# A change to a kernel

A Trainium2 kernel in raw Bass. Each change is traced through the code before it is run; then its result is given, and at the end why.

## The inputs

From the reference program:

~~~python
kernel_name = 'mk_xattn_ffn_d1_seqx_r8_850fe9'
~~~

The reference program's inputs, by name, type and shape:

~~~text
x: float32 [32, 64, 128]
ctx_1024: float32 [32, 64, 128]
mask_BxS2_ff1: float32 [32, 64]
L0_xattn_Wq: float32 [8, 128, 128]
L0_xattn_Wk: float32 [8, 128, 128]
L0_xattn_Wv: float32 [8, 128, 128]
L0_xattn_Wo: float32 [1024, 128]
L0_xattn_W1: float32 [128, 256]
L0_xattn_b1: float32 [256]
L0_xattn_W2: float32 [256, 128]
L0_xattn_b2: float32 [128]
L0_xattn_gamma: float32 [2]
L0_xattn_beta: float32 [2]
L0_ffn_router_w: float32 [16, 128]
L0_ffn_bias: float32 [16]
L0_ffn_gate_w: float32 [16, 128, 128]
L0_ffn_up_w: float32 [16, 128, 128]
L0_ffn_down_w: float32 [16, 128, 128]
L0_ffn_sh_gate_w: float32 [128, 256]
L0_ffn_sh_up_w: float32 [128, 256]
L0_ffn_sh_down_w: float32 [256, 128]
~~~

## The kernel

This version passes the check below. Parts that the changes do not touch are left out, as marked.

~~~python
from contextlib import ExitStack
import concourse.bass as bass
import concourse.mybir as mybir
import numpy as np
F32 = mybir.dt.float32
F32R = mybir.dt.float32r
ALU = mybir.AluOpType
ACT = mybir.ActivationFunctionType
AX = mybir.AxisListType
P = 128
NB, SEQ = 32, 64
T = NB * SEQ
NT = T // P
CH = 4
TPC = NT // CH
CW = T // CH
BPC = NB // CH
NH = 8
HP = NH // 2
NF = 2
NSH = 2
NE = 16
NX = NSH + NE
NG, EPG = 4, 4
TOPK = 4
MARK, TAKEN = 3.0e38, -3.0e38
ROUTE_SCALE = 2.5
BIG = 1.0e30
EPS_IN, EPS_ATTN = 1e-5, 1e-14
SRING = 3
LAG = 4
STEPS = 2 * CH
FEW = 2 * STEPS
def build(nc, x, ctx_in, mask, wq, wk, wv, wo, w1, b1, w2, b2, gamma, beta,
          router_w, bias, gate_w, up_w, down_w, sh_gate, sh_up, sh_down, out):
    es = ExitStack()
    with es:
        es.enter_context(nc.allow_non_contiguous_dma(reason="two small vectors"))
        def sb(name, shape, dt=F32):
            return es.enter_context(nc.sbuf_tensor(name, shape, dt))
        def sem(name):
            return es.enter_context(nc.semaphore(name))
        x_all = sb("x_all", [P, NT, P])
        ctx_all = sb("ctx_all", [P, NT, P])
# ... lines 45 to 54 left out
        wv_in, wo_in = wvo_in[:, 0], wvo_in[:, 1]
        w1_in = sb("w1_in", [P, NF * P])
        w2_in = sb("w2_in", [P, NF, P])
        w_exp = sb("w_exp", [P, NX, 3 * P])
        ident = sb("ident", [P, P])
        neg_half = sb("neg_half", [P, TPC])
        wT = sb("wT", [P, 3, NH, P])
        qk_hi, qk_lo = sb("qk_hi", [P, NH, P], F32R), sb("qk_lo", [P, NH, P], F32R)
        vo_hi, vo_lo = sb("vo_hi", [P, NH * P], F32R), sb("vo_lo", [P, NH * P], F32R)
        ctx_now = sb("ctx_now", [P, TPC, P])
        xnT_hi, xnT_lo = sb("xnT_hi", [P, CW], F32R), sb("xnT_lo", [P, CW], F32R)
        cT_hi, cT_lo = sb("cT_hi", [P, CW], F32R), sb("cT_lo", [P, CW], F32R)
        cT_m = sb("cT_m", [P, CW + SEQ])
        q_T = sb("q_T", [P, BPC, NH, SEQ])
        v_o = [sb(f"v_o{i}", [P, NH, P]) for i in range(2)]
        sc_m = [sb(f"sc_m{i}", [P, 2, HP, SEQ]) for i in range(SRING)]
        prob = [sb(f"prob{i}", [P, HP, 2, SEQ]) for i in range(2)]
        nmax = [sb(f"nmax{i}", [P, 2 * HP]) for i in range(SRING)]
        esum = [sb(f"esum{i}", [P, 2 * HP]) for i in range(SRING)]
# ... lines 74 to 99 left out
        act_hi = [w[:].rearrange("p h k -> p (h k)")[:, i * CW:(i + 1) * CW] for w in (qk_hi, qk_lo) for i in range(2)]
        act_lo = [w[:, i * CW:(i + 1) * CW] for w in (vo_hi, vo_lo) for i in range(2)]
        comb_dram = nc.dram_tensor("comb_dram", [2, P, P], F32, kind="Internal").ap()
        BATCH = [(0, NT // 2), (NT // 2, NT // 2)]
# ... lines 104 to 114 left out
                def take(width):
                    nonlocal at
                    at += n * width
                    return room[:, at - n * width:at].rearrange("p (t e) -> p t e", e=width)
# ... lines 119 to 124 left out
        bank = [es.enter_context(nc.psum_tensor(f"bank{i}", [P, CW], F32)) for i in range(8)]
# ... lines 126 to 130 left out
        ld_x0, ld_x, ld_c0, ld_c = sem("ld_x0"), sem("ld_x"), sem("ld_c0"), sem("ld_c")
# ... lines 132 to 139 left out
        wT_done = [sem(f"wT_done{i}") for i in range(3)]
        fold_done = sem("fold_done")
        fold_hi, fold_lo = sem("fold_hi"), sem("fold_lo")
        stat_ready = [sem(f"stat_ready{i}") for i in range(4)]
        mean_var_ready = [sem(f"mean_var_ready{i}") for i in range(4)]
        var_ready = [sem(f"var_ready{i}") for i in range(4)]
        rstd_step = [sem(f"rstd_step{i}") for i in range(4)]
        rstd_ready = [sem(f"rstd_ready{i}") for i in range(4)]
        norm_ready = [sem(f"norm_ready{i}") for i in range(4)]
        ctx_now_ready, b2_beta_ready, x2_ready = sem("ctx_now_ready"), sem("b2_beta_ready"), sem("x2_ready")
        work_full = [sem(f"work_full{i}") for i in range(3)]
        work_free = [sem(f"work_free{i}") for i in range(3)]
        xnT_hi_ready, xnT_ready = sem("xnT_hi_ready"), sem("xnT_ready")
        cT_hi_ready, cT_lo_ready, cT_m_ready = sem("cT_hi_ready"), sem("cT_lo_ready"), sem("cT_m_ready")
        sc_full, sc_taken, max_ready = sem("sc_full"), sem("sc_taken"), sem("max_ready")
        sub_ready, exp_ready, sum_ready, rsum_ready = sem("sub_ready"), sem("exp_ready"), sem("sum_ready"), sem("rsum_ready")
        prob_ready, t_full, prob_T_ready = sem("prob_ready"), sem("t_full"), sem("prob_T_ready")
        av_full, y_ready = sem("av_full"), sem("y_ready")
        post_full, post_free = sem("post_full"), sem("post_free")
# ... lines 159 to 168 left out
        act_hi_ready, act_lo_ready = sem("act_hi_ready"), sem("act_lo_ready")
        acc_copied = [sem(f"acc_copied{i}") for i in range(CH)]
        out_turned, out_ready, stored = sem("out_turned"), sem("out_ready"), sem("stored")
        fold_bank = [bank[6], bank[7], bank[3], bank[4]]
        USES = 2 + NH + 2 * TPC
        per_slot = USES // 3
        assert USES % 3 == 0
        QUERY, VALUE = 2, 2 + NH
        def nth_use(c, k):
            return c * per_slot + (k // 3 + 1)
        FIRST = [(0, 0), (0, 1), (1, 0), (1, 1), (2, 0), (2, 1), (3, 0), (3, 1),
                 (0, 2), (1, 2), (0, 3), (1, 3), (2, 2), (2, 3), (3, 2), (3, 3)]
        LATER = [(i, c) for i in range(2) for c in range(CH)]
        def early(j):
            return isinstance(j, int) and j == 0
        def weighted(n):
            return not (isinstance(n, int) and n < FEW and FIRST[n][0] < NSH)
        def weighed_count(n):
            return n + 1 - (sum(not weighted(m) for m in range(n + 1)) if isinstance(n, int) else NSH * CH)
        POSTS = 4
        def post_count(c, k):
            return c * POSTS + k
# ... lines 191 to 197 left out
        def _(sp):
            sp.dma_start(x_all[:, 0:TPC, :], x_t[:, 0:TPC, :]).then_inc(ld_x0, 16)
            sp.dma_start(wv_in, wv.rearrange("h d v -> d h v")).then_inc(ld_wv, 16)
            sp.dma_start(ctx_all[:, 0:TPC, :], c_t[:, 0:TPC, :]).then_inc(ld_c0, 16)
            sp.dma_start(wo_in, wo.rearrange("(h v) d -> v h d", v=P)).then_inc(ld_wo, 16)
            sp.dma_start(mask_row[:], mask.rearrange("b s -> (b s)").partition_broadcast(P)).then_inc(ld_mask, 16)
            sp.dma_start(small_in[0:NE, :], router_w).then_inc(ld_small, 16)
            sp.dma_start(small_in[NE:NE + NF, :], b1.rearrange("(j f) -> j f", f=P)).then_inc(ld_small, 16)
            sp.dma_start(x_all[:, TPC:, :], x_t[:, TPC:, :]).then_inc(ld_x, 16)
            sp.dma_start(ctx_all[:, TPC:, :], c_t[:, TPC:, :]).then_inc(ld_c, 16)
            sp.dma_start(gam[:], gamma.partition_broadcast(P)).then_inc(ld_vec, 16)
            sp.dma_start(bet[:], beta.partition_broadcast(P)).then_inc(ld_vec, 16)
            sp.dma_start(b2_row[:], b2.partition_broadcast(P)).then_inc(ld_vec, 16)
            sp.dma_start(bias_row[:], bias.partition_broadcast(P)).then_inc(ld_vec, 16)
            sp.dma_start(w1_in[:], w1).then_inc(ld_ffn, 16)
            sp.dma_start(w2_in[:], w2.rearrange("(j f) d -> f j d", f=P)).then_inc(ld_ffn, 16)
            for i, w in enumerate((sh_gate, sh_up)):
                sp.dma_start(w_exp[:, 0:NSH, i * P:(i + 1) * P], w.rearrange("d (e f) -> d e f", f=P)).then_inc(ld_exp, 16)
            sp.dma_start(w_exp[:, 0:NSH, 2 * P:], sh_down.rearrange("(e f) d -> f e d", f=P)).then_inc(ld_exp, 16)
            sp.dma_start(w_exp[:, NSH:, 0:P], gate_w.rearrange("e d f -> d e f")).then_inc(ld_exp, 16)
            sp.dma_start(w_exp[:, NSH:, P:2 * P], up_w.rearrange("e d f -> d e f")).then_inc(ld_exp, 16)
            sp.dma_start(w_exp[:, NSH:, 2 * P:], down_w.rearrange("e f d -> f e d")).then_inc(ld_exp, 16)
            rows = comb_dram.rearrange("a n p -> (a n) p")
            by_expert = comb_dram.rearrange("a (t e) p -> e (a t) p", e=NE)
            def to_all(e, t0, tn):
                return by_expert[bass.ds(e, 1), t0:t0 + tn].rearrange("e t p -> (e t) p").partition_broadcast(P)
            for b, (t0, tn) in enumerate(BATCH):
                sp.wait_ge(comb_T_ready, b + 1)
                sp.dma_start(rows[t0 * NE:(t0 + tn) * NE], comb_T[0:tn * NE, b, :]).then_inc(comb_stored, 16)
                sp.wait_ge(comb_stored, 16 * (b + 1))
                for i in range(2):
                    sp.dma_start(comb[i][:, t0 * P:(t0 + tn) * P].rearrange("p (t n) -> p t n", n=P),
                                 to_all(i, t0, tn)).then_inc(comb_loaded[i], 16)
            def load_combine(j, i, used):
                sp.wait_ge(weighed_ready, used)
                sp.dma_start(comb[i].rearrange("p (t n) -> p t n", n=P),
                             to_all(j * 2 + (i - NSH), 0, NT)).then_inc(comb_loaded[i], 16)
            for i in range(2):
                load_combine(2, i, weighed_count(FIRST.index((2 + i, CH - 1))))
            with sp.Fori(3, NX // 2) as j:
                load_combine(j, 0, weighed_count(j * STEPS - CH - 1))
                load_combine(j, 1, weighed_count(j * STEPS - 1))
            for c in range(CH):
                sp.wait_ge(out_ready, c + 1)
                sp.dma_start(out_t[:, c * TPC:(c + 1) * TPC, :],
                             x2[:, c * TPC:(c + 1) * TPC, :]).then_inc(stored, 16)
            sp.wait_ge(stored, 16 * CH)
        @block.gpsimd
        def _(pool):
            def inverse_root(n, c):
                pool.wait_ge(var_ready[n], c + 1)
                if n in (1, 2):
                    pool.tensor_tensor(rstd[n][:], var_eps[n][:], neg_half[:], ALU.pow).then_inc(rstd_step[n], 1)
                    pool.wait_ge(rstd_step[n], c + 1)
                    pool.tensor_scalar(rstd_g[n][:], rstd[n][:], gam[:, n - 1:n], None,
                                       ALU.mult).then_inc(rstd_ready[n], 1)
                else:
                    pool.tensor_tensor(rstd[n][:], var_eps[n][:], neg_half[:], ALU.pow).then_inc(rstd_ready[n], 1)
            def subtract_max(c, p):
                i = (c * TPC + p) % SRING
                pool.wait_ge(max_ready, c * TPC + (p + 1))
                pool.tensor_tensor(sc_m[i][:], sc_m[i][:],
                                   nmax[i][:].rearrange("p (b h) -> p b h", h=HP).unsqueeze(3)
                                   .to_broadcast([P, 2, HP, SEQ]), ALU.add).then_inc(sub_ready, 1)
            def normalise_probs(c, p):
                i = (c * TPC + p) % SRING
                pool.wait_ge(rsum_ready, c * TPC + (p + 1))
                if not (c == 0 and p < 2):
                    pool.wait_ge(t_full, c * TPC + (p - 1))
                pool.tensor_tensor(prob[p % 2][:].rearrange("p h b t -> p b h t"), sc_m[i][:],
                                   rsum[i][:].rearrange("p (b h) -> p b h", h=HP).unsqueeze(3)
                                   .to_broadcast([P, 2, HP, SEQ]), ALU.mult).then_inc(prob_ready, 1)
            def add_b2(c):
                pool.wait_ge(norm_ready[1], c + 1)
                if c:
                    pool.wait_ge(norm_ready[2], c)
                pool.tensor_tensor(x1_b2[:], x1[:], b2_beta[:].unsqueeze(1).to_broadcast([P, TPC, P]),
                                   ALU.add).then_inc(x1_b2_ready, 1)
            def add_beta(c):
                pool.wait_ge(norm_ready[0], c + 1)
                now = x_all[:, c * TPC:(c + 1) * TPC, :]
                pool.tensor_scalar(now, now, bet[:, 1:2], None, ALU.add).then_inc(x_beta_ready, 1)
            pool.memset(ident[:], 1.0).then_inc(const_step, 1)
            pool.wait_ge(const_step, 1)
            pool.affine_select(out=ident[:], in_=ident[:], compare_op=ALU.is_equal, fill=0.0, base=0,
# ... lines 283 to 295 left out
            pool.wait_ge(ld_vec, 64)
            pool.tensor_scalar(b2_beta[:], b2_row[:], bet[:, 0:1], None, ALU.add).then_inc(b2_beta_ready, 1)
            pool.wait_ge(b2_beta_ready, 1)
            def split_lo(part, e, slot):
                a, b = (0, 2 * P) if part == "gu" else (2 * P, 3 * P)
                hi, lo = (gu_hi_ready, gu_lo_ready) if part == "gu" else (dn_hi_ready, dn_lo_ready)
                pool.wait_ge(hi, e + 1)
                pool.tensor_tensor(we_lo[slot][:, a:b], w_exp[:, bass.ds(e, 1), a:b].rearrange("p e n -> p (e n)"),
                                   we_hi[slot][:, a:b].bitcast(F32), ALU.subtract).then_inc(lo, 1)
            for c in range(CH + 1):
                now, last, before = c < CH, c >= 1, c >= 2
                if last:
                    normalise_probs(c - 1, 3)
                if before:
                    inverse_root(2, c - 2)
                if last:
                    add_beta(c - 1)
                if before and now:
                    for part in ("gu", "dn"):
                        split_lo(part, c - 2, c - 2)
                if c == CH:
                    for e in (2, 3):
                        for part in ("gu", "dn"):
                            split_lo(part, e, e)
                if before and now:
                    inverse_root(3, c - 2)
                if now:
                    subtract_max(c, 0)
                if last:
                    inverse_root(1, c - 1)
                if not now:
                    break
                subtract_max(c, 1)
# ... lines 329 to 337 left out
            def weigh(j, k):
                n = j * STEPS + k
                i, c = (FIRST if early(j) else LATER)[k]
                pool.wait_ge(s_u_ready, n + 1)
                pool.wait_ge(act_lo_ready, n - 1)
                if early(j):
                    i -= NSH
                    if c in (0, CH // 2):
                        pool.wait_ge(comb_loaded[i], 16 if c == 0 else 32)
                elif c == 0:
                    pool.wait_ge(comb_loaded[i], j * 16 + 16)
                pool.tensor_tensor(act[k % 2], s_u[k % 2], comb[i][:, c * CW:(c + 1) * CW], ALU.mult).then_inc(weighed_ready, 1)
            def experts(j, last):
                for k in range(STEPS):
                    if k == 0:
                        split_lo("gu", j * 2 + 1, 1)
                    if k == 3:
                        split_lo("dn", j * 2, 0)
                    if k == 4 and not last:
                        split_lo("gu", j * 2 + 2, 0)
                    if k == 5:
                        split_lo("dn", j * 2 + 1, 1)
                    weigh(j, k)
            add_b2(CH - 1)
            inverse_root(3, CH - 2)
            for k in range(FEW):
                if weighted(k):
                    weigh(0, k)
                if k == 5:
                    inverse_root(2, CH - 1)
                if k == 6:
                    inverse_root(3, CH - 1)
                if 8 <= k < 12:
                    pool.wait_ge(act_lo_ready, k)
                    pool.wait_ge(act_hi_ready, k + 1)
                    pool.tensor_tensor(act_lo[k % 4], act[k % 2], act_hi[k % 4].bitcast(F32),
                                       ALU.subtract).then_inc(act_lo_ready, 1)
                if k == 13:
                    split_lo("gu", 4, 0)
            with pool.Fori(2, NX // 2 - 1) as j:
                experts(j, False)
            experts(NX // 2 - 1, True)
        @block.scalar
        def _(a):
            a.dma_start(wqk_in[:, 0], wq.rearrange("h d k -> d h k")).then_inc(ld_wq, 16)
            a.dma_start(wqk_in[:, 1], wk.rearrange("h d k -> d h k")).then_inc(ld_wk, 16)
            def copy_ctx(c):
                if c:
                    a.wait_ge(work_full[1], nth_use(c - 1, 1))
                a.copy(ctx_now[:], ctx_all[:, bass.ts(c, TPC), :]).then_inc(ctx_now_ready, 1)
            def xnT_high(c):
                a.wait_ge(work_full[0], nth_use(c, 0))
                if c:
                    a.wait_ge(work_full[(VALUE - 1) % 3], nth_use(c - 1, VALUE - 1))
                a.copy(xnT_hi[:], work[0][:]).then_inc(xnT_hi_ready, 1)
            def cT_high(c):
                a.wait_ge(work_full[1], nth_use(c, 1))
                if c:
                    a.wait_ge(work_full[(USES - 1) % 3], nth_use(c - 1, USES - 1))
                a.copy(cT_hi[:], work[1][:]).then_inc(cT_hi_ready, 1)
            def query(c, h):
                k = QUERY + h
                a.wait_ge(work_full[k % 3], nth_use(c, k))
                if h == 0 and c:
                    a.wait_ge(sc_full, c * TPC)
                a.copy(q_T[:, :, h, :], work[k % 3][:].rearrange("p (b s) -> p b s", s=SEQ)
                       ).then_inc(work_free[k % 3], 1)
            def value(c, p):
                if not (c == 0 and p < 2):
                    a.wait_ge(av_full, c * TPC + (p - 1))
                for j in range(2):
                    k = VALUE + 2 * p + j
                    a.wait_ge(work_full[k % 3], nth_use(c, k))
                    a.copy(v_o[p % 2][:, j * HP:(j + 1) * HP, :].rearrange("p h d -> p (h d)"),
                           work[k % 3][:]).then_inc(work_free[k % 3], 1)
            def exponent(c, p):
                a.wait_ge(sub_ready, c * TPC + (p + 1))
                i = (c * TPC + p) % SRING
                a.activation(sc_m[i][:], sc_m[i][:], ACT.Exp).then_inc(exp_ready, 1)
            def spread(c, p):
                a.wait_ge(t_full, c * TPC + (p + 1))
                if not (c == 0 and p < 2):
                    a.wait_ge(av_full, c * TPC + (p - 1))
                for s in range(2):
                    rows = slice(s * SEQ, (s + 1) * SEQ)
                    last = a.copy(prob_T[p % 2][rows, :, s, :],
                                  t_bank[rows, :].rearrange("p (h s) -> p h s", s=SEQ))
                last.then_inc(prob_T_ready, 1)
            def turn_x1(c):
                a.wait_ge(post_full, c * POSTS + 1)
                a.activation(x1_T[:], post_bank[:], ACT.Identity, bias=bet[:, 0:1]).then_inc(post_free, 1)
            def hidden(c, j):
                a.wait_ge(post_full, c * POSTS + (2 + j))
                a.activation(hid[:, j, :], post_bank[:], ACT.Relu,
                             bias=small_T[:, NE + j:NE + j + 1]).then_inc(post_free, 1)
            def xm_high(c):
                a.wait_ge(xm_full, c + 1)
                if c:
                    a.wait_ge(mT_lo_ready, c)
                    a.wait_ge(logits_full, c)
                a.copy(xm_T[:], xm_bank[c][:]).then_inc(xm_T_ready, 1)
                a.wait_ge(xm_T_ready, c + 1)
                a.copy(mT_hi[:, bass.ts(c, CW)], xm_T[:]).then_inc(mT_hi_ready, 1)
            def fold_high(i):
                a.wait_ge(fold_done, i + 1)
                hi, half = (qk_hi, qk_hi, vo_hi, vo_hi)[i], i % 2
                dst = hi[:, half * HP:(half + 1) * HP, :].rearrange("p h d -> p (h d)") if i < 2 else \
                    hi[:, half * CW:(half + 1) * CW]
                a.copy(dst, fold_bank[i][:]).then_inc(fold_hi, 1)
            def router_sigmoid(b):
                t0, tn = BATCH[b]
                a.wait_ge(logits_ready, (t0 + tn) // TPC)
                if b == 0:
                    a.activation(scratch[b].score, logits[:, t0:t0 + tn, :], ACT.Exp, scale=-1.0).then_inc(sigmoid_ready, 1)
                else:
                    a.activation(scratch[b].score, logits[:, t0:t0 + tn, :], ACT.Sigmoid).then_inc(sigmoid_ready, 1)
            def split_hi(part, e, slot):
                a0, b0 = (0, 2 * P) if part == "gu" else (2 * P, 3 * P)
                hi = gu_hi_ready if part == "gu" else dn_hi_ready
                a.copy(we_hi[slot][:, a0:b0],
                       w_exp[:, bass.ds(e, 1), a0:b0].rearrange("p e n -> p (e n)")).then_inc(hi, 1)
            for i in range(3):
                a.wait_ge(w_turned, 2 * i + 1)
                a.copy(wT[:, i, 0:HP, :].rearrange("p h d -> p (h d)"), bank[2 * i][:]).then_inc(wT_done[i], 1)
                if i == 1:
                    a.wait_ge(ld_c0, 16)
                    copy_ctx(0)
            for i in range(2):
                fold_high(i)
            for c in range(CH + 1):
                now, last, before = c < CH, c >= 1, c >= 2
                if last:
                    spread(c - 1, 2)
                if now:
                    xnT_high(c)
                    cT_high(c)
                if c == 0:
# ... lines 475 to 477 left out
                    a.wait_ge(small_zero, 1)
                    a.copy(small_T[:, 0:NE + NF], t_bank[:, 0:NE + NF]).then_inc(small_done, 1)
                    a.wait_ge(small_done, 1)
                    a.wait_ge(zero_done, 1)
# ... lines 482 to 505 left out
                exponent(c, 2)
                if last:
                    hidden(c - 1, 0)
                value(c, 2)
                if last:
                    hidden(c - 1, 1)
                spread(c, 1)
                exponent(c, 3)
                value(c, 3)
                if c + 1 < CH:
                    if c == 0:
                        a.wait_ge(ld_c, 16)
                    copy_ctx(c + 1)
                if c:
                    if c == 1:
                        a.wait_ge(ld_exp, 6 * 16)
                    for part in ("gu", "dn"):
                        split_hi(part, c - 1, c - 1)
            def gate(j, k):
                n = j * STEPS + k
                a.wait_ge(h_full, n + 1)
                if not (early(j) and k < 2):
                    a.wait_ge(s_u_ready, n - 1)
                a.activation(silu[k % 2], h_bank[k % 2][:], ACT.Silu).then_inc(silu_ready, 1)
            def act_high(j, k):
                n = j * STEPS + k
                if weighted(n):
                    a.wait_ge(weighed_ready, weighed_count(n))
                else:
                    a.wait_ge(s_u_ready, n + 1)
                if not (early(j) and k < 4):
                    a.wait_ge(down_full, n - 3)
                a.copy(act_hi[k % 4], act[k % 2]).then_inc(act_hi_ready, 1)
            def experts(j, last):
                for k in range(STEPS):
# ... lines 541 to 551 left out
                        split_hi("dn", j * 2 + 1, 1)
                    gate(j, k)
                    act_high(j, k - 1)
            for k in range(FEW):
                gate(0, k)
                if k == 2:
                    turn_x1(CH - 1)
                if k == 3:
                    hidden(CH - 1, 0)
                if k == 4:
                    hidden(CH - 1, 1)
                if k == 9:
                    xm_high(CH - 1)
                    router_sigmoid(1)
                if 1 <= k <= 12:
                    act_high(0, k - 1)
                if k == 5:
                    xm_high(CH - 2)
                if k == 14:
                    act_high(0, 12)
                    a.wait_ge(u_full, FIRST.index((0, CH - 1)) + 1)
                    split_hi("gu", 4, 0)
                if k == 15:
                    act_high(0, 13)
# ... lines 576 to 580 left out
            for c in range(0, CH, 2):
                a.wait_ge(down_full, NX * CH - CH + c + 1)
                a.copy(q_flat[:, c * CW:(c + 1) * CW], acc[c][:]).then_inc(acc_copied[c], 1)
        @block.vector
        def _(v):
            def statistics(n, c, src):
                for t in range(TPC):
                    last = v.bn_stats(stat[n][:, t, :], src[:, t, :])
                last.then_inc(stat_ready[n], 1)
                v.wait_ge(stat_ready[n], c + 1)
                for t in range(TPC):
                    last = v.bn_aggr(mean_var[n][:, t, :], stat[n][:, t, :])
                last.then_inc(mean_var_ready[n], 1)
                v.wait_ge(mean_var_ready[n], c + 1)
                v.tensor_scalar(var_eps[n][:], mean_var[n][:, :, 1], EPS_ATTN if n in (1, 2) else EPS_IN, None,
                                ALU.add).then_inc(var_ready[n], 1)
            def normalise(n, c, src):
                v.wait_ge(rstd_ready[n], c + 1)
                by = rstd_g if n in (1, 2) else rstd
                for t in range(TPC):
                    last = v.tensor_scalar(cen[n][:, t, :], src[:, t, :], mean_var[n][:, t, 0:1], by[n][:, t:t + 1],
                                           ALU.subtract, ALU.mult)
                last.then_inc(norm_ready[n], 1)
            def tokens(t, c):
                return t[:, c * TPC:(c + 1) * TPC, :]
            def residual(c):
                normalise(2, c, z)
                v.wait_ge(norm_ready[2], c + 1)
                v.wait_ge(x_beta_ready, c + 1)
                v.tensor_tensor(tokens(x2, c), ffn_n[:], tokens(x_beta, c), ALU.add).then_inc(x2_ready, 1)
                v.wait_ge(x2_ready, c + 1)
            def xnT_low(c):
                v.wait_ge(xnT_hi_ready, c + 1)
                v.tensor_tensor(xnT_lo[:], work[0][:], xnT_hi[:].bitcast(F32), ALU.subtract).then_inc(work_free[0], 1)
# ... lines 615 to 623 left out
            def query(c, h):
                k = QUERY + h
                v.wait_ge(work_full[k % 3], nth_use(c, k))
                v.tensor_copy(q_T[:, :, h, :], work[k % 3][:].rearrange("p (b s) -> p b s", s=SEQ)
                              ).then_inc(work_free[k % 3], 1)
# ... lines 629 to 650 left out
            def add_ctx(c, p):
                v.wait_ge(av_full, c * TPC + (p + 1))
                tile = y[:, bass.ds(c * TPC + p, 1), :].rearrange("p o d -> p (o d)")
                v.tensor_tensor(tile, av_bank[:, 0:P], tile, ALU.add).then_inc(y_ready, 1)
            def add_ffn(c):
                v.wait_ge(post_full, c * POSTS + 4)
                v.wait_ge(x1_b2_ready, c + 1)
                v.tensor_tensor(z[:], post_bank[:].rearrange("p (t d) -> p t d", d=P), x1_b2[:],
                                ALU.add).then_inc(post_free, 1)
                v.wait_ge(post_free, post_count(c, 4))
            def xm_low(c):
                v.wait_ge(mT_hi_ready, c + 1)
                v.tensor_tensor(mT_lo[:, bass.ts(c, CW)], xm_T[:], mT_hi[:, bass.ts(c, CW)].bitcast(F32),
                                ALU.subtract).then_inc(mT_lo_ready, 1)
            def take_logits(c):
                v.wait_ge(logits_full, c + 1)
                v.tensor_copy(logits[:, bass.ts(c, TPC), :],
                              xm_bank[c][:].rearrange("p (t n) -> p t n", n=P)[:, :, 0:NE]).then_inc(logits_ready, 1)
            def fold_low(i):
                v.wait_ge(fold_hi, i + 1)
                half = i % 2
                dst, src = (w[:, half * HP:(half + 1) * HP, :].rearrange("p h d -> p (h d)") if i < 2 else
                            w[:, half * CW:(half + 1) * CW] for w in ((qk_lo, qk_hi) if i < 2 else (vo_lo, vo_hi)))
                v.tensor_tensor(dst, fold_bank[i][:], src.bitcast(F32), ALU.subtract).then_inc(fold_lo, 1)
# ... lines 675 to 687 left out
            def done(ins):
                steps[0] += 1
                ins.then_inc(route_step, 1)
                v.wait_ge(route_step, steps[0])
            def by_token(t, b, n):
                t0, tn = BATCH[b]
                return t[:, t0:t0 + tn].unsqueeze(2).to_broadcast([P, tn, n])
            def bias_scores(b):
                r = scratch[b]
                v.wait_ge(sigmoid_ready, b + 1)
                if b == 0:
                    done(v.tensor_scalar(r.m_tmp, r.score, 1.0, None, ALU.add))
                    done(v.reciprocal(r.score, r.m_tmp))
                v.memset(r.choice[:, :, NE:], MARK)
                done(v.tensor_tensor(r.biased, r.score, bias_row[:].unsqueeze(1).to_broadcast([P, r.n, NE]), ALU.add))
            def group_scores(b):
                r = scratch[b]
                s4 = r.biased.rearrange("p t (g n) -> p t g n", n=EPG)
                v.tensor_tensor(r.pair_sum[:, :, :, 0:3], s4[:, :, :, 0:3], s4[:, :, :, 1:4], ALU.add)
                v.tensor_tensor(r.pair_sum[:, :, :, 3:5], s4[:, :, :, 0:2], s4[:, :, :, 2:4], ALU.add)
                done(v.tensor_tensor(r.pair_sum[:, :, :, 5:6], s4[:, :, :, 0:1], s4[:, :, :, 3:4], ALU.add))
                done(v.tensor_reduce(r.g_score, r.pair_sum, AX.X, ALU.max))
            def keep_groups(b):
                r = scratch[b]
                mine = r.g_score.unsqueeze(3).to_broadcast([P, r.n, NG, NG])
                other = r.g_score.unsqueeze(2).to_broadcast([P, r.n, NG, NG])
                before = lower[:].unsqueeze(1).to_broadcast([P, r.n, NG, NG])
                if b == 0:
                    v.wait_ge(const_step, 4)
                v.tensor_tensor(r.gg_a, other, mine, ALU.is_gt)
                done(v.tensor_tensor(r.gg_b, other, mine, ALU.is_equal))
                done(v.tensor_tensor(r.gg_b, r.gg_b, before, ALU.mult))
                done(v.tensor_tensor(r.gg_a, r.gg_a, r.gg_b, ALU.add))
                done(v.tensor_reduce(r.g_rank, r.gg_a, AX.X, ALU.add))
                drop = r.g_rank.unsqueeze(3).to_broadcast([P, r.n, NG, EPG])
                less = r.g_less.unsqueeze(3).to_broadcast([P, r.n, NG, EPG])
                v.tensor_scalar(r.g_less, r.g_rank, 1.5, -1.0, ALU.is_gt, ALU.mult)
                done(v.scalar_tensor_tensor(r.m_tmp.rearrange("p t (g n) -> p t g n", n=EPG), drop, 1.5,
                                            r.biased.rearrange("p t (g n) -> p t g n", n=EPG), ALU.is_lt, ALU.mult))
                done(v.tensor_tensor(r.choice[:, :, 0:NE].rearrange("p t (g n) -> p t g n", n=EPG),
                                     r.m_tmp.rearrange("p t (g n) -> p t g n", n=EPG), less, ALU.add))
            def keep_experts(b):
                r = scratch[b]
                t0, tn = BATCH[b]
                for t in range(tn):
                    last = v.max(top8[:, t0 + t, :], r.choice[:, t, 0:NE])
                done(last)
                done(v.memset(top8[:, t0:t0 + tn, TOPK:], MARK))
                for t in range(tn):
                    last = v.match_replace(r.taken[:, t, :], top8[:, t0 + t, :], r.choice[:, t, :], TAKEN)
                done(last)
            def combine(b):
                r = scratch[b]
                t0, tn = BATCH[b]
                total = w_sum[:, t0:t0 + tn]
                done(v.scalar_tensor_tensor(r.kept_score, r.taken[:, :, 0:NE], TAKEN, r.score,
                                            ALU.is_equal, ALU.mult))
                done(v.tensor_reduce(total, r.kept_score, AX.X, ALU.add))
                done(v.tensor_scalar(total, total, 1e-20, None, ALU.add))
                done(v.reciprocal(w_inv[:, t0:t0 + tn], total))
                v.scalar_tensor_tensor(comb_w[:, t0:t0 + tn, :], r.kept_score, ROUTE_SCALE, by_token(w_inv, b, NE),
                                       ALU.mult, ALU.mult).then_inc(route_done, 1)
            def take_combine(b):
                rows = BATCH[b][1] * NE
                v.wait_ge(comb_turned, b + 1)
                v.tensor_copy(comb_T[0:rows, b, :], comb_bank[b][0:rows, 0:P]).then_inc(comb_T_ready, 1)
            for c in range(CH + 1):
# ... lines 755 to 799 left out
                if c == 0:
                    v.wait_ge(ld_x, 16)
                    v.wait_ge(ld_c, 16)
                if c + 1 < CH:
                    statistics(0, c + 1, tokens(x_all, c + 1))
# ... lines 805 to 819 left out
            def gate_up(j, k):
# ... lines 821 to 823 left out
                if not weighted(n):
                    if k >= 2:
                        v.wait_ge(act_lo_ready, n - 1)
                    v.tensor_tensor(act[k % 2], u_bank[k % 2][:], silu[k % 2], ALU.mult).then_inc(s_u_ready, 1)
                    return
                if weighted(n - 2):
                    v.wait_ge(weighed_ready, weighed_count(n - 2))
                v.tensor_tensor(s_u[k % 2], u_bank[k % 2][:], silu[k % 2], ALU.mult).then_inc(s_u_ready, 1)
            def act_low(j, k):
                n = j * STEPS + k
                v.wait_ge(act_hi_ready, n + 1)
                v.tensor_tensor(act_lo[k % 4], act[k % 2], act_hi[k % 4].bitcast(F32),
                                ALU.subtract).then_inc(act_lo_ready, 1)
            last = CH - 1
            for k in range(FEW):
                gate_up(0, k)
                if k == 0:
                    take_combine(0)
                    normalise(1, last, tokens(y, last))
                if k == 1:
                    residual(last - 1)
                if k == 2:
                    statistics(3, last - 1, tokens(x2, last - 1))
                if k == 3:
                    act_low(0, 2)
                    normalise(3, last - 1, tokens(x2, last - 1))
                if k == 5:
                    add_ffn(last)
                    statistics(2, last, z)
                    act_low(0, 4)
                    xm_low(last - 1)
                if k == 6:
                    take_logits(last - 1)
                    residual(last)
                    statistics(3, last, tokens(x2, last))
                    act_low(0, 5)
                if k == 8:
                    act_low(0, 7)
                if k == 9:
                    xm_low(last)
                    take_logits(last)
                    bias_scores(1)
                    group_scores(1)
                if k == 10:
                    keep_groups(1)
                if k == 11:
                    keep_experts(1)
                    combine(1)
                    take_combine(1)
                if 1 <= k < 8 and k not in (3, 5, 6):
                    act_low(0, k - 1)
                if k == 7:
                    normalise(3, last, tokens(x2, last))
                if k == 14:
                    v.wait_ge(act_lo_ready, 12)
                    act_low(0, 12)
                if k == 15:
                    act_low(0, 13)
                    act_low(0, 14)
            with v.Fori(2, NX // 2) as j:
                for k in range(STEPS):
                    gate_up(j, k)
                    act_low(j, k - 1)
            act_low(NX // 2, -1)
            for c in range(1, CH, 2):
                v.wait_ge(down_full, NX * CH - CH + c + 1)
                v.tensor_copy(q_flat[:, c * CW:(c + 1) * CW], acc[c][:]).then_inc(acc_copied[c], 1)
            for c in range(CH):
                v.wait_ge(out_turned, c + 1)
                v.tensor_tensor(x2[:, c * TPC:(c + 1) * TPC, :], (h_bank + u_bank)[c][:].rearrange("p (t d) -> p t d", d=P),
                                x2[:, c * TPC:(c + 1) * TPC, :], ALU.add).then_inc(out_ready, 1)
        @block.tensor
        def _(pe):
            def three(dst, w_hi, w_lo, m_hi, m_lo, start, stop):
                pe.matmul(dst, w_hi, m_hi, start=start, stop=False)
                pe.matmul(dst, w_hi, m_lo, start=False, stop=False)
                return pe.matmul(dst, w_lo, m_hi, start=False, stop=stop)
            def work_bank(c, k):
                if not (c == 0 and k < 3):
                    pe.wait_ge(work_free[k % 3], nth_use(c, k) - 1)
                return work[k % 3]
            def turn_xn(c):
                w = work_bank(c, 0)
                pe.wait_ge(norm_ready[0], c + 1)
                for t in range(TPC):
                    last = pe.transpose(w[:, t * P:(t + 1) * P], xn[:, t, :], ident[:])
                last.then_inc(work_full[0], 1)
            def turn_ctx(c):
                w = work_bank(c, 1)
                pe.wait_ge(ctx_now_ready, c + 1)
                for t in range(TPC):
                    last = pe.transpose(w[:, t * P:(t + 1) * P], ctx_now[:, t, :], ident[:])
                last.then_inc(work_full[1], 1)
            def queries(c, heads):
                pe.wait_ge(work_free[0], nth_use(c, 0))
                for h in heads:
                    k = QUERY + h
                    w = work_bank(c, k)
                    three(w[:], qk_hi[:, h, :], qk_lo[:, h, :], xnT_hi[:], xnT_lo[:], True, True
                          ).then_inc(work_full[k % 3], 1)
            def values(c, p):
                if p == 0:
                    pe.wait_ge(cT_lo_ready, c + 1)
                tok = slice(p * P, (p + 1) * P)
                for j in range(2):
                    k = VALUE + 2 * p + j
                    w = work_bank(c, k)
                    cols = slice(j * CW, (j + 1) * CW)
                    three_moving(w[:], cT_hi[:, tok], cT_lo[:, tok], vo_hi[:, cols], vo_lo[:, cols]
                                 ).then_inc(work_full[k % 3], 1)
            def three_moving(dst, w_hi, w_lo, m_hi, m_lo):
                return three(dst, w_hi, w_lo, m_hi, m_lo, True, True)
            def scores(c, p):
                if p == 0:
                    for k in range(VALUE - 3, VALUE):
                        pe.wait_ge(work_free[k % 3], nth_use(c, k))
                    pe.wait_ge(work_free[1], nth_use(c, 1))
                if not (c == 0 and p == 0):
                    pe.wait_ge(sc_taken, c * TPC + p)
# ... lines 943 to 968 left out
            def post_bank_for(c, k):
                pe.wait_ge(post_free, post_count(c, k))
            def turn_x1(c):
                pe.wait_ge(norm_ready[1], c + 1)
                if 0 < c < CH - 1:
                    pe.wait_ge(logits_ready, c)
                if c == CH - 1:
                    post_bank_for(c, 0)
                for t in range(TPC):
                    last = pe.transpose(post_bank[:, t * P:(t + 1) * P], x1[:, t, :], ident[:])
                last.then_inc(post_full, 1)
            def ffn_up(c, j):
                post_bank_for(c, 1 + j)
                pe.matmul(post_bank[:], w1_in[:, j * P:(j + 1) * P], x1_T[:],
                          start=True, stop=True).then_inc(post_full, 1)
            def ffn_down(c):
                post_bank_for(c, 3)
                for t in range(TPC):
                    for j in range(NF):
                        last = pe.matmul(post_bank[:, t * P:(t + 1) * P], hid[:, j, t * P:(t + 1) * P],
                                         w2_in[:, j, :], start=(j == 0), stop=(j == NF - 1))
                last.then_inc(post_full, 1)
            def turn_xm(c):
                if c == CH - 2:
                    pe.wait_ge(work_free[2], nth_use(CH - 1, USES - 1))
                    pe.wait_ge(comb_T_ready, 1)
                else:
                    post_bank_for(c, POSTS)
                pe.wait_ge(norm_ready[3], c + 1)
                for t in range(TPC):
                    last = pe.transpose(xm_bank[c][:, t * P:(t + 1) * P], xm[:, t, :], ident[:])
                last.then_inc(xm_full, 1)
            def route(c):
                pe.wait_ge(xm_T_ready, c + 1)
                for t in range(TPC):
                    last = pe.matmul(xm_bank[c][:, t * P:(t + 1) * P], xm_T[:, t * P:(t + 1) * P], small_T[:],
                                     start=True, stop=True)
                last.then_inc(logits_full, 1)
# ... lines 1007 to 1083 left out
            def turn_combine(b):
                t0, tn = BATCH[b]
                pe.wait_ge(route_done, b + 1)
                if b == 0:
                    pe.wait_ge(work_free[2], nth_use(CH - 1, USES - 1))
                else:
                    pe.wait_ge(logits_ready, CH)
                pe.transpose(comb_bank[b][0:tn * NE, 0:P], comb_w[:, t0:t0 + tn, :].rearrange("p t e -> p (t e)"),
                             ident[:]).then_inc(comb_turned, 1)
            def up(j, k):
                n = j * STEPS + k
# ... lines 1095 to 1106 left out
                three(u_bank[k % 2][:], we_hi[i][:, P:2 * P], we_lo[i][:, P:2 * P], mT_hi[:, cols], mT_lo[:, cols],
                      True, True).then_inc(u_full, 1)
            def down(j, k, stop=False):
                n = j * STEPS + k
                if isinstance(j, int) and n < FEW:
                    i, c = FIRST[n]
                    pe.wait_ge(dn_lo_ready, i + 1)
                else:
                    i, c = LATER[k]
                    if c == 0:
                        pe.wait_ge(dn_lo_ready, j * 2 + (i + 1) - (2 if k < 0 else 0))
                pe.wait_ge(act_lo_ready, n + 1)
                start = isinstance(j, int) and n < FEW and i == 0
                three(acc[c][:], we_hi[i][:, 2 * P:], we_lo[i][:, 2 * P:], act_hi[k % 4], act_lo[k % 4],
                      start, stop).then_inc(down_full, 1)
            for k in range(FEW):
                up(0, k)
                if k == 0:
                    attend(CH - 1, TPC - 1)
                    turn_combine(0)
                    pe.wait_ge(y_ready, NT)
                if k == 2:
                    turn_x1(CH - 1)
                if k == 3:
                    ffn_up(CH - 1, 0)
                if k == 4:
                    ffn_up(CH - 1, 1)
                if k == 5:
                    ffn_down(CH - 1)
                if k == 12:
                    pe.wait_ge(logits_ready, CH - 1)
                if k == 9:
                    turn_xm(CH - 1)
                if LAG <= k < 14 and k != 10:
                    down(0, k - LAG)
                if k == 5:
                    turn_xm(CH - 2)
                if k == 6:
                    route(CH - 2)
                if k == 9:
                    route(CH - 1)
                    down(0, 6)
                if k == 13:
                    turn_combine(1)
                    pe.wait_ge(comb_T_ready, 2)
                    down(0, 10)
                    down(0, 11)
            for k in range(STEPS):
                up(2, k)
                down(2, k - LAG)
            with pe.Fori(3, NX // 2) as j:
# ... lines 1158 to 1169 left out
_INS = ['x', 'ctx_1024', 'mask_BxS2_ff1', 'L0_xattn_Wq', 'L0_xattn_Wk', 'L0_xattn_Wv', 'L0_xattn_Wo', 'L0_xattn_W1',
# ... lines 1171 to 1173 left out
def kernel(**inputs):
# ... lines 1175 to 1178 left out
    for name in _INS:
        a = np.ascontiguousarray(inputs[name])
        arrays[f"in_{name}"] = a
        args.append(nc.dram_tensor(f"in_{name}", a.shape, mybir.dt.from_np(a.dtype), kind="ExternalInput").ap())
    args.append(nc.dram_tensor("out_x", (NB, SEQ, P), F32, kind="ExternalOutput").ap())
# ... lines 1184 to 1187 left out
~~~

## The check

Each version is built for the chip and then run in the instruction-level simulator with its race detector on. The run must end, and the outputs must be finite and agree with the reference within bounds. A version can fail by a data race, a semaphore race, a deadlock, NaN or inf, wrong values, a read of memory that it has not written, or a refusal by the build. The simulator fills memory that was never written with NaN and refuses most reads of bytes that still belong to an earlier tile.

## Change 1, to the kernel above

~~~diff
--- before.py
+++ after.py
@@ -61,7 +61,6 @@
         wT = sb("wT", [P, 3, NH, P])
         qk_hi, qk_lo = sb("qk_hi", [P, NH, P], F32R), sb("qk_lo", [P, NH, P], F32R)
         vo_hi, vo_lo = sb("vo_hi", [P, NH * P], F32R), sb("vo_lo", [P, NH * P], F32R)
-        ctx_now = sb("ctx_now", [P, TPC, P])
         xnT_hi, xnT_lo = sb("xnT_hi", [P, CW], F32R), sb("xnT_lo", [P, CW], F32R)
         cT_hi, cT_lo = sb("cT_hi", [P, CW], F32R), sb("cT_lo", [P, CW], F32R)
         cT_m = sb("cT_m", [P, CW + SEQ])
@@ -146,7 +145,7 @@
         rstd_step = [sem(f"rstd_step{i}") for i in range(4)]
         rstd_ready = [sem(f"rstd_ready{i}") for i in range(4)]
         norm_ready = [sem(f"norm_ready{i}") for i in range(4)]
-        ctx_now_ready, b2_beta_ready, x2_ready = sem("ctx_now_ready"), sem("b2_beta_ready"), sem("x2_ready")
+        b2_beta_ready, x2_ready = sem("b2_beta_ready"), sem("x2_ready")
         work_full = [sem(f"work_full{i}") for i in range(3)]
         work_free = [sem(f"work_free{i}") for i in range(3)]
         xnT_hi_ready, xnT_ready = sem("xnT_hi_ready"), sem("xnT_ready")
@@ -178,6 +177,7 @@
             return c * per_slot + (k // 3 + 1)
         FIRST = [(0, 0), (0, 1), (1, 0), (1, 1), (2, 0), (2, 1), (3, 0), (3, 1),
                  (0, 2), (1, 2), (0, 3), (1, 3), (2, 2), (2, 3), (3, 2), (3, 3)]
+        POOL_LOW = (0, 1, 2, 3, 8, 9, 10, 11)
         LATER = [(i, c) for i in range(2) for c in range(CH)]
         def early(j):
             return isinstance(j, int) and j == 0
@@ -308,15 +308,14 @@
                     normalise_probs(c - 1, 3)
                 if before:
                     inverse_root(2, c - 2)
-                if last:
+                if last and now:
                     add_beta(c - 1)
                 if before and now:
                     for part in ("gu", "dn"):
                         split_lo(part, c - 2, c - 2)
                 if c == CH:
-                    for e in (2, 3):
-                        for part in ("gu", "dn"):
-                            split_lo(part, e, e)
+                    for part in ("gu", "dn"):
+                        split_lo(part, 2, 2)
                 if before and now:
                     inverse_root(3, c - 2)
                 if now:
@@ -358,20 +357,29 @@
                     if k == 5:
                         split_lo("dn", j * 2 + 1, 1)
                     weigh(j, k)
-            add_b2(CH - 1)
-            inverse_root(3, CH - 2)
+            def act_low(k):
+                if k:
+                    pool.wait_ge(act_lo_ready, k)
+                pool.wait_ge(act_hi_ready, k + 1)
+                pool.tensor_tensor(act_lo[k % 4], act[k % 2], act_hi[k % 4].bitcast(F32),
+                                   ALU.subtract).then_inc(act_lo_ready, 1)
+            for part in ("gu", "dn"):
+                split_lo(part, 3, 3)
             for k in range(FEW):
+                if k == 2:
+                    add_b2(CH - 1)
+                if k == 3:
+                    inverse_root(3, CH - 2)
                 if weighted(k):
                     weigh(0, k)
-                if k == 5:
+                if k in POOL_LOW:
+                    act_low(k)
+                if k == 3:
+                    add_beta(CH - 1)
+                if k == 4:
                     inverse_root(2, CH - 1)
                 if k == 6:
                     inverse_root(3, CH - 1)
-                if 8 <= k < 12:
-                    pool.wait_ge(act_lo_ready, k)
-                    pool.wait_ge(act_hi_ready, k + 1)
-                    pool.tensor_tensor(act_lo[k % 4], act[k % 2], act_hi[k % 4].bitcast(F32),
-                                       ALU.subtract).then_inc(act_lo_ready, 1)
                 if k == 13:
                     split_lo("gu", 4, 0)
             with pool.Fori(2, NX // 2 - 1) as j:
@@ -381,10 +389,6 @@
         def _(a):
             a.dma_start(wqk_in[:, 0], wq.rearrange("h d k -> d h k")).then_inc(ld_wq, 16)
             a.dma_start(wqk_in[:, 1], wk.rearrange("h d k -> d h k")).then_inc(ld_wk, 16)
-            def copy_ctx(c):
-                if c:
-                    a.wait_ge(work_full[1], nth_use(c - 1, 1))
-                a.copy(ctx_now[:], ctx_all[:, bass.ts(c, TPC), :]).then_inc(ctx_now_ready, 1)
             def xnT_high(c):
                 a.wait_ge(work_full[0], nth_use(c, 0))
                 if c:
@@ -459,9 +463,6 @@
             for i in range(3):
                 a.wait_ge(w_turned, 2 * i + 1)
                 a.copy(wT[:, i, 0:HP, :].rearrange("p h d -> p (h d)"), bank[2 * i][:]).then_inc(wT_done[i], 1)
-                if i == 1:
-                    a.wait_ge(ld_c0, 16)
-                    copy_ctx(0)
             for i in range(2):
                 fold_high(i)
             for c in range(CH + 1):
@@ -512,10 +513,6 @@
                 spread(c, 1)
                 exponent(c, 3)
                 value(c, 3)
-                if c + 1 < CH:
-                    if c == 0:
-                        a.wait_ge(ld_c, 16)
-                    copy_ctx(c + 1)
                 if c:
                     if c == 1:
                         a.wait_ge(ld_exp, 6 * 16)
@@ -558,12 +555,12 @@
                     turn_x1(CH - 1)
                 if k == 3:
                     hidden(CH - 1, 0)
-                if k == 4:
+                    act_high(0, 2)
                     hidden(CH - 1, 1)
-                if k == 9:
+                if k == 8:
                     xm_high(CH - 1)
                     router_sigmoid(1)
-                if 1 <= k <= 12:
+                if 1 <= k <= 12 and k != 3:
                     act_high(0, k - 1)
                 if k == 5:
                     xm_high(CH - 2)
@@ -831,6 +828,8 @@
                 v.tensor_tensor(s_u[k % 2], u_bank[k % 2][:], silu[k % 2], ALU.mult).then_inc(s_u_ready, 1)
             def act_low(j, k):
                 n = j * STEPS + k
+                if early(j) and k - 1 in POOL_LOW:
+                    v.wait_ge(act_lo_ready, k)
                 v.wait_ge(act_hi_ready, n + 1)
                 v.tensor_tensor(act_lo[k % 4], act[k % 2], act_hi[k % 4].bitcast(F32),
                                 ALU.subtract).then_inc(act_lo_ready, 1)
@@ -845,40 +844,37 @@
                 if k == 2:
                     statistics(3, last - 1, tokens(x2, last - 1))
                 if k == 3:
-                    act_low(0, 2)
                     normalise(3, last - 1, tokens(x2, last - 1))
-                if k == 5:
+                if k == 4:
                     add_ffn(last)
                     statistics(2, last, z)
+                if k == 5:
                     act_low(0, 4)
-                    xm_low(last - 1)
-                if k == 6:
-                    take_logits(last - 1)
                     residual(last)
                     statistics(3, last, tokens(x2, last))
+                if k == 6:
                     act_low(0, 5)
+                    xm_low(last - 1)
+                    take_logits(last - 1)
+                if k == 7:
+                    normalise(3, last, tokens(x2, last))
+                    act_low(0, 6)
                 if k == 8:
+                    take_logits(last)
+                    xm_low(last)
                     act_low(0, 7)
                 if k == 9:
-                    xm_low(last)
-                    take_logits(last)
                     bias_scores(1)
                     group_scores(1)
+                    keep_groups(1)
                 if k == 10:
-                    keep_groups(1)
+                    keep_experts(1)
                 if k == 11:
-                    keep_experts(1)
                     combine(1)
                     take_combine(1)
-                if 1 <= k < 8 and k not in (3, 5, 6):
-                    act_low(0, k - 1)
-                if k == 7:
-                    normalise(3, last, tokens(x2, last))
-                if k == 14:
-                    v.wait_ge(act_lo_ready, 12)
-                    act_low(0, 12)
+                if k >= 14:
+                    act_low(0, k - 2)
                 if k == 15:
-                    act_low(0, 13)
                     act_low(0, 14)
             with v.Fori(2, NX // 2) as j:
                 for k in range(STEPS):
@@ -910,9 +906,12 @@
                 last.then_inc(work_full[0], 1)
             def turn_ctx(c):
                 w = work_bank(c, 1)
-                pe.wait_ge(ctx_now_ready, c + 1)
+                if c == 0:
+                    pe.wait_ge(ld_c0, 16)
+                if c == 1:
+                    pe.wait_ge(ld_c, 16)
                 for t in range(TPC):
-                    last = pe.transpose(w[:, t * P:(t + 1) * P], ctx_now[:, t, :], ident[:])
+                    last = pe.transpose(w[:, t * P:(t + 1) * P], ctx_all[:, c * TPC + t, :], ident[:])
                 last.then_inc(work_full[1], 1)
             def queries(c, heads):
                 pe.wait_ge(work_free[0], nth_use(c, 0))
@@ -1129,23 +1128,21 @@
                     turn_x1(CH - 1)
                 if k == 3:
                     ffn_up(CH - 1, 0)
+                    ffn_up(CH - 1, 1)
                 if k == 4:
-                    ffn_up(CH - 1, 1)
-                if k == 5:
                     ffn_down(CH - 1)
+                if k == 8:
+                    turn_xm(CH - 1)
                 if k == 12:
                     pe.wait_ge(logits_ready, CH - 1)
-                if k == 9:
-                    turn_xm(CH - 1)
-                if LAG <= k < 14 and k != 10:
+                if LAG <= k < 14:
                     down(0, k - LAG)
                 if k == 5:
                     turn_xm(CH - 2)
                 if k == 6:
                     route(CH - 2)
-                if k == 9:
+                if k == 8:
                     route(CH - 1)
-                    down(0, 6)
                 if k == 13:
                     turn_combine(1)
                     pe.wait_ge(comb_T_ready, 2)
~~~

### Trace

1. The diff, in order.
 - SBUF `ctx_now` and semaphore `ctx_now_ready` go. `POOL_LOW = (0,1,2,3,8,9,10,11)` is new.
 - Pool: `add_beta(3)` leaves the c == CH trip for k == 3. The expert-3 splits move just before the `FEW` loop. `add_b2(3)` goes to k == 2, `inverse_root(3, 2)` to k == 3, `inverse_root(2, 3)` to k == 4. Pool `act_low` covers `POOL_LOW` and touches `act`, `act_hi`, `act_lo`, `act_lo_ready`.
 - ACT: `copy_ctx` and its waits go. `act_high(0, 2)` sits between the two `hidden` calls at k == 3. `xm_high(3)` and `router_sigmoid(1)` move to k == 8.
 - DVE: `act_low` gets a hand-over wait, and the `FEW` tail is reordered.
 - PE: `turn_ctx` reads `ctx_all` behind `ld_c0`/`ld_c`. `ffn_up`, `ffn_down`, `turn_xm(3)`, `route(3)` and `down(0, 6)` move.

2. `turn_ctx`. The bytes of `ctx_all[:, 0:TPC]` come from the SP load that increments `ld_c0`, the rest from `ld_c`. PE waits `ld_c0` 16 at c = 0 and `ld_c` 16 at c = 1, and the later trips follow on PE. The operand is F32 in SBUF with 128 columns, the same form as before. Could a later write land under the read? If `y` names the bytes of `ctx_all` (its definition is left out), `add_ctx(c, p)` writes chunk c only after `av_full`, which PE raises after that chunk's transposes. MATMULs complete in program order, so the read is over.

3. Waits lost with `copy_ctx`: ACT's `ld_c0`, `ld_c`, `work_full[1]`, and PE's edge to ACT. DVE keeps `v.wait_ge(ld_c, 16)`. At c = 0 PE's edge through `ctx_now_ready` to ACT's copies out of banks 0 and 2 is gone. `turn_ctx` writes only `work[1]`; the bank behind that name and the place of the first call are left out, so nothing printed shows a collision. No other printed line uses `ctx_now`.

4. Who produces each low part? Pool 0-3 and 8-11. DVE: 4 (k=5), 5 (k=6), 6 (k=7), 7 (k=8), 12 (k=14), 13 and 14 (k=15), and 15 through `act_low(2, -1)`. Each occurs once.
 Can two engines' increments swap? Pool's first has no predecessor, and its later ones wait `act_lo_ready >= k`. DVE waits at k - 1 in `POOL_LOW`, thus `>= 4` for 4 and `>= 12` for 12. Pool's 8 waits for 8, which includes DVE's 7. The count is therefore a total order.

5. Pool's new accesses at k = 0..3. `act[k % 2]` is written by `gate_up` on DVE, read by `act_high`, and `act_hi_ready >= k + 1` orders both. The next writer, DVE at n = 2, waits `act_lo_ready` 1, and n = 3 waits 2. `weigh(0, 4)` waits 3, with Pool's own subtract 2 having waited for `act_hi_ready` 3.
 `act_lo` lies on `vo_hi`/`vo_lo`, which PE reads in `values`. Is Pool behind those reads? ACT waits `work_full` inside `value(3, 3)`, printed, before any `act_high`, and Pool waits for ACT. Slot reuse at n = 4..7 and 8..11 passes through `down_full >= n - 3` in `act_high`.

6. Circular waits, k = 0..3.
 - PE k=0 is unchanged, then up 1. ACT gate 1 needs `h_full` 2 and high 0 needs `s_u_ready` 1, and Pool low 0 follows. DVE `gate_up` 2 needs `act_lo_ready` 1, now present.
 - ACT k=2: `turn_x1` needs PE `turn_x1`, which needs `norm_ready[1]` 4 from DVE k=0. High 1 follows, Pool low 1, then DVE `gate_up` 3.
 - Pool k=2: `add_b2(3)` needs `norm_ready[2]` 3, from `residual(2)` at DVE k=1. That needs `inverse_root(2, 2)` and `add_beta(2)`, both before the `FEW` loop.
 - ACT k=3: `hidden(3, 0)` frees post count 14. PE's second `ffn_up` waits for exactly 14. High 2 needs `s_u_ready` 3 from DVE k=2, not blocked. `hidden(3, 1)` makes 15, which `ffn_down` wants.
 - Pool k=3: `inverse_root(3, 2)` needs `var_ready[3]` 3 from DVE k=2. DVE `normalise(3, 2)` is then served. Low 3 needs ACT k=4 high 3, which needs `s_u_ready` 4 from DVE `gate_up` 3, issued before that normalise.

7. Middle trips, k = 4..7.
 - DVE k=4 `add_ffn(3)` needs post 16 of `post_full` and `x1_b2_ready` 4, which Pool k=2 gave. Pool `weigh(4)` and `inverse_root(2, 3)` follow `s_u_ready` 5 and `var_ready[2]` 4.
 - DVE k=5: low 4 waits `act_hi_ready` 5, from high 4 after `weighed_ready` 1. `residual(3)` then needs `rstd_ready[2]` 4 (Pool k=4) and `x_beta_ready` 4 (Pool k=3). Both come earlier.
 - Does `statistics(3, 3)`, now at k=5, overwrite `mean_var[3]` under `normalise(3, 2)`? Low 4's wait leads back through `weighed_ready` 1 to `s_u_ready` 5, raised by a DVE instruction behind that normalise on a strict FIFO, so the read is done.
 - DVE k=6 `xm_low(2)`, `take_logits(2)`: ACT k=5 `xm_high(2)` and PE k=6 `route(2)` precede. Logits count 3 means `turn_xm(2)` has finished with `xm`, so `normalise(3, 3)` at k=7 may write it. Its `rstd_ready[3]` 4 comes from Pool k=6, after `weigh(6)`, which needs only `gate_up` 6.

8. Trip k = 8. PE: up 8, `turn_xm(3)` (post_free 16, `norm_ready[3]` 4), down 4 (`act_lo_ready` 5), `route(3)`. ACT: gate 8, `xm_high(3)` needing `mT_lo_ready` 3 and `logits_full` 3, both from k=6, then `router_sigmoid(1)` waiting `logits_ready` 4. DVE `gate_up` 8 needs `act_lo_ready` 7, its own low 6. `take_logits(3)` comes before low 7, so ACT gets its 4 and issues high 7, and low 7 proceeds. Had low 7 stood first, it would have locked; it does not.

9. Trips 9..15. High 10 at ACT k=11 needs `down_full` 7, and `down(0, 6)` now runs at PE k=10. Downs issue 0..11 once each, in order. `down(0, 8)` keeps the wait on `logits_ready` 3, and 10 follows `comb_T_ready` 2.
 DVE k=11 `take_combine(1)` waits for PE k=13 `turn_combine(1)`. Up 13 and down 9 before it need `s_u_ready` up to 12 and `act_lo_ready` 10, available. Pool `weigh(12)` gets `comb_loaded[0]` 32 after that. DVE low 12 at k=14 waits 12 and `act_hi_ready` 13, from ACT k=14. Low 13 and 14 keep their places at k=15; the ACT line for high 14 is left out and unchanged.

10. Expert 3. Pool's splits wait `gu_hi_ready`/`dn_hi_ready` 4. ACT's split of expert 3 is in a left-out line. Earlier, `inverse_root(1, 3)` stood behind these splits and ACT's `turn_x1` at k=2 depended on it, so ACT must do that split before k=2. The consumer `down` waits `dn_lo_ready` 4; the waits inside `up` are left out. Router scratch: `keep_groups` one trip earlier stays behind `sigmoid_ready` 2 and its own `done` waits.

11. Weighing. No printed wait lacks its increment and no shared buffer loses its order. The riskiest access is Pool's write of `act_lo[0..3]` over the `vo` tensors, closed by `pool.wait_ge(act_hi_ready, k + 1)` behind ACT's `value`. The remaining doubt is bank aliasing in the left-out lines around the first `turn_ctx`. The forecast is a pass.

Verdict before the run: it passes the check (chance of passing: 83 in 100).

### Result

The version passed the check.

## Why change 1 passed

A near version deadlocked:

~~~text
DeadlockException: Deadlock detected!
simulate(): machine quiescent with 23 timeline(s) still parked — deadlock:
  core 0 I-1775: parked on SemWait { wait: SyncWait { sync_type: semaphore, id: 205, ant_name: Some("act_lo_ready"), wait_mode: sem_ge_imm, wait_value: Some(8), wait_reg: None }, receive_overhead_ns: 7 }
  core 0 I-3034: parked on SemWait { wait: SyncWait { sync_type: semaphore, id: 202, ant_name: Some("s_u_ready"), wait_mode: sem_ge_imm, wait_value: Some(10), wait_reg: None }, receive_overhead_ns: 29 }
[cut]
~~~

From that version to this one:

~~~diff
--- before.py
+++ after.py
@@ -863,6 +863,6 @@
                     take_logits(last)
                     xm_low(last)
+                    act_low(0, 7)
                 if k == 9:
-                    act_low(0, 7)
                     bias_scores(1)
                     group_scores(1)
~~~

The tightest place is DVE's trip k = 8, where `act_low(0, 7)` has a bound on each side.

It must follow `take_logits(last)`. ACT's trip 8 runs `router_sigmoid(1)`, which waits `logits_ready` 4, before `act_high(0, 7)` supplies `act_hi_ready` 8.

It must also precede `gate_up(0, 9)`. `FIRST[9]` is (1, 2), which is not weighted, so `v.wait_ge(act_lo_ready, n - 1)` asks for 8. The eighth increment is low 7, on DVE itself. Pool cannot supply it, since its low 8 also waits for 8.

The near version put the call in `if k == 9:`, after `gate_up(0, 9)`. DVE then waits for its own later instruction. The parked `act_lo_ready` 8 fits DVE and Pool's `act_low(8)` alike, and by its value PE's `down(0, 7)`, which stands behind `up(0, 11)`, whose waits are left out; the message names no engine. The parked `s_u_ready` 10 is what `gate_up(0, 9)` would have raised; its waiter may be ACT's `act_high(0, 9)` or a wait in the left-out lines of PE's `up`.

In the kernel before the change the call also stood in trip 8. The rule comes from the code: an engine must issue an increment before its own wait that needs it. The simulator pass does not settle behaviour on the chip.

The trace in hindsight. The forecast was right. Step 8 decided it: it found the lower bound, low 7 after `take_logits(3)`. The upper bound is missing. Step 9 covers trips 9..15 without the wait in `gate_up(0, 9)` for `act_lo_ready` 8, although steps 5 and 8 apply the same wait at n = 2, 3 and 8.

Step 7 is false in "needs only gate_up 6": `weigh(0, 6)` also waits `act_lo_ready` 5, from DVE's low 4 at k = 5, and `comb_loaded[1]` 16, because `FIRST[6]` is (3, 0). Low 4 is issued earlier, so no cycle follows.

Step 9's `s_u_ready` count for up 13 rested on left-out lines; step 10's place for ACT's expert-3 split was inferred from the kernel before the change, which passes. The pass settles, for the simulator, the bank doubt in steps 3 and 11.

To carry over. When a subtract that raises a shared counter is moved between unrolled trips, check both bounds: it must follow what its producer engine waits for, and precede the first wait on its own engine that needs its increment.
